# A change to a kernel

A Trainium2 kernel in raw Bass. Each change is traced through the code before it is run; then its result is given, and at the end why.

## The inputs

From the reference program:

~~~python
kernel_name = 'mk_gnn_preln_d2_gnn_r8_7b115a'
~~~

The reference program's inputs, by name, type and shape:

~~~text
x: float32 [12500, 128]
src: int32 [212500]
dst: int32 [212500]
edge_type_8: int32 [212500]
L0_gnn_W_rel: float32 [8, 128, 128]
L0_gnn_W_self: float32 [128, 128]
L0_gnn_b_conv: float32 [128]
L0_gnn_ln1_g: float32 [128]
L0_gnn_ln1_b: float32 [128]
L0_gnn_ln2_g: float32 [128]
L0_gnn_ln2_b: float32 [128]
L0_gnn_W1: float32 [128, 512]
L0_gnn_b1: float32 [512]
L0_gnn_W2: float32 [512, 128]
L0_gnn_b2: float32 [128]
L1_gnn_coeffs_t: float32 [3]
L1_gnn_lin_weight: float32 [3, 128, 128]
L1_gnn_lin_bias: float32 [3, 128]
L1_gnn_att_src: float32 [3, 1, 4, 32]
L1_gnn_att_dst: float32 [3, 1, 4, 32]
~~~

## The kernel

This version passes the check below. Parts that the changes do not touch are left out, as marked.

~~~python
import concourse.bass as bass
import numpy as np
from concourse import mybir
from contextlib import ExitStack
P = 128
N, E, D, R, H = 12500, 212500, 128, 8, 512
HEADS, HC = 4, 32
BLOCKS = -(-N // P)
TAIL_ROWS = N - (BLOCKS - 1) * P
# ... lines 10 to 20 stand in the diff
MAIN = GROUPS - 1
SLOTS = 4
BIG = float(2.0 ** 100)
SLICES = (0, 2, 8, CHUNKS)
# ... lines 25 to 31 stand in the diff
ACT = mybir.ActivationFunctionType
AX = mybir.AxisListType
class Chain:
    def __init__(self, eng, sem, base=0):
        self.eng, self.sem, self.base, self.n = eng, sem, base, 0
    def step(self, ins):
        self.beside(ins)
        self.wait()
    def beside(self, ins):
        self.n += 1
        ins.then_inc(self.sem, 1)
    def wait(self):
        self.eng.wait_ge(self.sem, self.base + self.n)
class Stops:
    def __init__(self, sem):
        self.sem = sem
    def __call__(self, eng):
        eng.sem_inc(self.sem, 1)
RSQRT_STEPS = 3 + 4 * NEWTON
# ... lines 51 to 61 left out
STATS_STEPS = 2 + RSQRT_STEPS + 2
def stats_steps(nc, chain, stop, rows, stats, mv, mean, var, tmp, rstd, shift):
    v = nc.vector
    n = len(rows)
    stop(chain.eng)
    for j, row in enumerate(rows[:-1]):
        v.bn_stats(stats[:, j, :], row)
    chain.step(v.bn_stats(stats[:, n - 1, :], rows[-1]))
    stop(chain.eng)
    for j in range(n - 1):
        v.bn_aggr(mv[:, j, :], stats[:, j, :])
    chain.step(v.bn_aggr(mv[:, n - 1, :], stats[:, n - 1, :]))
    chain.step(v.tensor_copy(var, mv[:, :, 1]))
    rsqrt_steps(nc, chain, rstd, var, tmp)
    chain.step(v.scalar_tensor_tensor(shift, mv[:, :, 0], -1.0, rstd, ALU.mult, ALU.mult))
def build(nc, x, src, dst, typ, W_rel, W_self, b_conv, g1, b1n, g2, b2n, W1, b1, W2, b2,
# ... lines 78 to 82 left out
    with ctx:
        sb = lambda name, shape, dt=f32: ctx.enter_context(nc.sbuf_tensor(name, shape, dt))
        pb = lambda name, shape, dt=f32: ctx.enter_context(nc.psum_tensor(name, shape, dt))
        sem = lambda name: ctx.enter_context(nc.semaphore(name))
        ident = sb("ident", [P, P])
        ident4 = sb("ident4", [P, HEADS, P], bf16)
        iota = sb("iota", [P, P])
        iota1 = sb("iota1", [P, P])
        iota1b = sb("iota1b", [P, P], bf16)
        iotap = sb("iotap", [P, 1])
        upper = sb("upper", [P, P])
        w_all = sb("w_all", [P, R * D + D])
        w1 = sb("w1", [P, H])
        w2 = sb("w2", [P, H // P, D])
        b1col = sb("b1col", [P, H // P])
        wx = sb("wx", [P, XT + HEADS])
        bx = sb("bx", [P, XT + HEADS])
        rows = sb("rows", [P, 4, D])
        cols = sb("cols", [P, 2])
        coef = sb("coef", [P, 3])
        x_res = sb("x_res", [P, BLOCKS + SPARE, D])
        agg = sb("agg", [P, BLOCKS + SPARE, D])
        am = sb("am", [P, BLOCKS + 1, 2 * HEADS])
        idx_all = sb("idx_all", [P, GROUPS + SLOTS, CHUNKS], i32)
# ... lines 107 to 113 stand in the diff
        ways_all = sb("ways_all", [P, GROUPS])
        sel = sb("sel", [P, 2, GROUPS])
        pen = sb("pen", [P, 2, GROUPS])
        plan = sb("plan", [1, GROUPS, 4], i32)
# ... lines 118 to 129 stand in the diff
        rel = sb("rel", [P, CHUNKS])
        dist = sb("dist", [P, CHUNKS])
        low = sb("low", [P, CHUNKS], i16)
        key = sb("key", [P, 2, CHUNKS])
        G = sb("G", [P, SLOTS, CHUNKS, XT])
        onehot = sb("onehot", [P, CHUNKS, P])
        M = sb("M", [P, CHUNKS, HEADS, HD])
# ... lines 137 to 139 left out
        Z = sb("Z", [P, 5, HEADS])
# ... lines 141 to 153 left out
        g_flat = G[:, :, :, :].rearrange("p s a b -> p (s a b)")
# ... lines 155 to 171 stand in the diff
        part = lambda k: g_flat[:, 2 * k * BATCH * D:2 * (k + 1) * BATCH * D].rearrange("p (s b d) -> p s b d", s=2, d=D)
# ... lines 173 to 177 left out
        S = agg_flat[:, 0:(BLOCKS + 1) * XT].rearrange("p (b k) -> p b k", k=XT)
# ... lines 179 to 189 left out
        out_sb = g_flat[:, 0:4 * BATCH * D].rearrange("p (s b d) -> p s b d", s=4, d=D)
# ... lines 191 to 202 stand in the diff
        tables_ready = [sem("tables_ready0"), sem("tables_ready1")]
        idx_ready = [sem("idx_ready0"), sem("idx_ready1")]
        gathered = [[sem(f"gathered{k}_{i}") for i in range(SLOTS)] for k in range(2)]
# ... lines 206 to 218 left out
        fade_asked, fade_ready, z_ready, w_ready, wcol_ready, msg_ready, pick_ready, sum_ps, state_done = (sem(n) for n in (
            "fade_asked", "fade_ready", "z_ready", "w_ready", "wcol_ready", "msg_ready", "pick_ready", "sum_ps", "state_done"))
        rest_free, rest_idx, rest_gathered = sem("rest_free"), sem("rest_idx"), sem("rest_gathered")
# ... lines 222 to 227 stand in the diff
        def load_count(eng):
# ... lines 229 to 237 left out
        block = ctx.enter_context(nc.Block())
# ... lines 239 to 252 stand in the diff
            with sp.Fori(0, BLOCKS // 2) as i:
# ... lines 254 to 273 left out
            for q in range(BATCHES):
                sp.wait_ge(fin_done, q + 1)
                lo = q * BATCH
                nb = BATCH - 1 if q == BATCHES - 1 else BATCH
                sp.dma_start(out[lo * P:(lo + nb) * P, :].rearrange("(b p) d -> p b d", p=P), x_res[:, lo:lo + nb, :]).then_inc(s_out, 16)
            sp.dma_start(out[(BLOCKS - 1) * P:N, :], x_res[0:TAIL_ROWS, BLOCKS - 1, :]).then_inc(s_out, 16)
            sp.wait_ge(s_out, 16 * (BATCHES + 1))
# ... lines 281 to 294 stand in the diff
            g.memset(am[:, :, :], 0.0).then_inc(s_pool, 1)
            g.iota(iota[:, :], pattern=[[1, P]], base=0, channel_multiplier=0,
                   allow_small_or_imprecise_dtypes=True).then_inc(s_pool, 1)
            g.iota(iota1[:, :], pattern=[[1, P]], base=1, channel_multiplier=0,
                   allow_small_or_imprecise_dtypes=True).then_inc(s_pool, 1)
            g.iota(iota1b[:, :], pattern=[[1, P]], base=1, channel_multiplier=0,
# ... lines 301 to 310 stand in the diff
                            pattern=[[1, P]], channel_multiplier=-1).then_inc(s_pool, 1)
# ... lines 312 to 374 left out
            with pool.Fori(0, n) as i:
# ... lines 376 to 378 left out
                gather(xt_table, MAIN % SLOTS, XT, rest_gathered)
# ... lines 380 to 397 stand in the diff
                act.dma_start(cols[:, 1:2], b2n.rearrange("(p o) -> p o", o=1)).then_inc(s_load, 16)
                act.dma_start(b1col[:, :], b1.rearrange("(c p) -> p c", p=P)).then_inc(s_load, 16)
                act.dma_start(linb[:, :], lin_b.rearrange("b o -> o b")).then_inc(s_load, 16)
                act.dma_start(atts[:, 0, :], att_src.rearrange("b q h c -> (q h c) b")).then_inc(s_load, 16)
                act.dma_start(atts[:, 1, :], att_dst.rearrange("b q h c -> (q h c) b")).then_inc(s_load, 16)
            act.sem_inc(xwB_sb, 2)
# ... lines 404 to 427 stand in the diff
                    next_indices(0, i * SLOTS + s, s, i * (16 * CHUNKS) + 16 * CHUNKS)
            act.wait_ge(s_plan, 2)
# ... lines 430 to 516 left out
        @block.vector
# ... lines 518 to 535 stand in the diff
            dve.sem_inc(s_setdve, 1)
# ... lines 537 to 543 stand in the diff
            ch.step(v.tensor_copy(turn, base_all[:, :]))
# ... lines 545 to 599 stand in the diff
            c.step(v.memset(step1[:, :, 0:1], 0.0))
            for k in (1, 2, 4, 8):
                c.beside(v.tensor_copy(step2[:, :, 0:k], step1[:, :, 0:k]))
# ... lines 603 to 609 stand in the diff
            c.step(v.tensor_scalar(step1, step1, -(P - 1) / 2, None, ALU.add))
            c.beside(v.tensor_tensor(step2, step1, step1, ALU.mult))
            c.step(v.tensor_scalar(nkey_all[:, :, :].bitcast(i16), dst16[:, :, :], P - 1, None, ALU.bitwise_and))
# ... lines 613 to 619 stand in the diff
            c.step(v.tensor_scalar(spanc[:, 4:5], spani[:, :], 1.0, None, ALU.add))
# ... lines 621 to 623 left out
            c.step(v.tensor_scalar(spanc[:, 11:12], iotap[0:GROUPS, :], float(MAIN), None, ALU.is_equal))
# ... lines 625 to 635 stand in the diff
            dve.sem_inc(s_plan, 1)
# ... lines 637 to 642 left out
            def add_sums(c, n, g, first, k):
                dve.wait_ge(agg_done, n + 1)
                dve_stop(dve)
                for w in range(2):
                    row = row_of(agg, first + w)
                    c.beside(v.scalar_tensor_tensor(row, banks[4 + k][:, 0:D], sel[:, w, bass.ds(g, 1)], row, ALU.mult, ALU.add))
# ... lines 649 to 654 stand in the diff
                for k in range(2):
# ... lines 656 to 661 left out
            base, RPASS, RHEAD = MAIN * 2, 15, 2
            dve.sem_inc(again_free, 1)
            n = load_count(dve)
            with dve.Fori(0, n) as i:
# ... lines 666 to 694 left out
                dve.sem_inc(again_free, 1)
            dve.wait_ge(idx_ready[0], (MAIN // SLOTS) * SLOTS + SLOTS)
# ... lines 697 to 703 stand in the diff
            def second_stats(c, q, s):
# ... lines 705 to 711 left out
            n0, DENSE = c.n, STATS_STEPS * 3 + 1
            with dve.Fori(0, BATCHES // 2) as i:
                for s in range(2):
# ... lines 715 to 727 left out
                    for j in range(BATCH):
                        dve.wait_ge(xt_ps, q * BATCH + j + 1)
                        dve.wait_ge(s_xt[j % 2], q * (32 * slot_blocks(j % 2)) + (16 + 32 * (j // 2)))
                        v.tensor_tensor(xt_sbuf[:, j % 2, :], banks[4 + 3 * (j % 2)][:, 0:XT + HEADS], bx[:, :], ALU.add).then_inc(xt_sb, 1)
            STEPS = dict(prep=9, scores=2, nodes=11, edges=6, merge=3)
# ... lines 733 to 739 stand in the diff
                c.step(v.tensor_tensor(keyed, in_run[:, k, :, :], nk.rearrange("p (o c) -> p o c", o=1).to_broadcast([P, RUNS, CHUNKS]), ALU.mult))
# ... lines 741 to 777 left out
            def edges(c, n, s, k, late):
# ... lines 779 to 788 left out
                c.step(v.tensor_scalar(z[:, :, :], z2[:, :, :], 0.0, None, ALU.min))
# ... lines 790 to 798 stand in the diff
                for lo, hi in zip(SLICES, SLICES[1:]):
# ... lines 800 to 802 left out
            def merge(c, n, g, first, k):
# ... lines 804 to 809 left out
                for w in range(2):
                    row = S[:, bass.ds(first + w, 1), :].rearrange("p a c -> p (a c)")
# ... lines 812 to 815 left out
            START = STEPS["prep"] * 2 + STEPS["scores"]
# ... lines 817 to 835 left out
            MISSED = STEPS["merge"]
# ... lines 837 to 854 left out
            RPASS, RHEAD = PASS + 16, 2
# ... lines 856 to 897 left out
            for q in range(BATCHES):
                s = q % 4
                lo = q * BATCH
# ... lines 901 to 905 left out
                v.tensor_tensor(x_res[:, lo:lo + BATCH, :], x_res[:, lo:lo + BATCH, :], out_sb[:, s, :, :], ALU.add).then_inc(fin_done, 1)
# ... lines 907 to 929 stand in the diff
                pe.wait_ge(xwA_sb, b + 1)
                pe.wait_ge(xwB_sb, b + 1)
# ... lines 932 to 952 stand in the diff
            t.matmul(banks[2][:, 128:128 + ng], spanc[:, 4:5].to_broadcast([ng, P]), ident[0:ng, 0:ng], start=True, stop=True).then_inc(s_setpe, 1)
            def add_edges(n, s, k, landed):
                pe.wait_ge(*landed)
                pe.wait_ge(oh_ready, n + 1)
                pe_stop(pe)
# ... lines 958 to 965 stand in the diff
            pe.wait_ge(s_plan, 2)
# ... lines 967 to 973 left out
            def up(q, j):
                pe.wait_ge(t_sb, q * (2 * BATCH) + j + 1)
                for c in range(H // P):
                    ins = t.matmul(banks[1 + j % 2][:, c * P:(c + 1) * P], w1[:, c * P:(c + 1) * P], tT[:, j % 2, :], start=True, stop=True)
                ins.then_inc(up_ps, 1)
            with pe.Fori(0, BATCHES // 2) as i:
                for s in range(2):
# ... lines 981 to 984 left out
                    for j in range(BATCH):
# ... lines 986 to 990 left out
                        for c in range(H // P):
                            ins = t.matmul(banks[3 + 3 * (j % 2)][:, 0:P], hid[:, j % 2, c, :], w2[:, c, :], start=(c == 0), stop=(c == H // P - 1))
# ... lines 993 to 1076 left out
~~~

## The check

Each version is built for the chip and then run in the instruction-level simulator with its race detector on. The run must end, and the outputs must be finite and agree with the reference within bounds. A version can fail by a data race, a semaphore race, a deadlock, NaN or inf, wrong values, a read of memory that it has not written, or a refusal by the build. The simulator fills memory that was never written with NaN and refuses most reads of bytes that still belong to an earlier tile.

## Change 1, to the kernel above

~~~diff
--- before.py
+++ after.py
@@ -10,11 +10,13 @@
 CHUNKS = 16
 GROUP = CHUNKS * P
 GROUPS = -(-E // GROUP)
-LAST_FULL = (E - (GROUPS - 1) * GROUP) // CHUNKS
-LAST_REST = (E - (GROUPS - 1) * GROUP) % CHUNKS
 BATCH = 7
 BATCHES = BLOCKS // BATCH
 SPARE = BATCH
+WIDE = 14
+ROUNDS = BLOCKS // WIDE
+TURNS = 3
+FIRST_TURN = 3
 XT = D + HEADS
 HD = HC + 1
 RUNS = 4
@@ -25,7 +27,8 @@
 EPS = 1e-5
 MAGIC = float(0x5F3759DF)
 NEWTON = 3
-assert BLOCKS % BATCH == 0 and GROUPS % SLOTS == 0 and BLOCKS % 2 == 0 and (MAIN - 3) % SLOTS == 0
+LAST = E - (GROUPS - 1) * GROUP
+assert BLOCKS % WIDE == 0 and FIRST_TURN + -(-2 * CHUNKS // TURNS) <= WIDE and BLOCKS % BATCH == 0 and GROUPS % SLOTS == 0 and BLOCKS % 2 == 0 and (MAIN - 3) % SLOTS == 0
 f32, bf16 = mybir.dt.float32, mybir.dt.bfloat16
 i16, i32, u32 = mybir.dt.int16, mybir.dt.int32, mybir.dt.uint32
 ALU = mybir.AluOpType
@@ -107,7 +110,7 @@
         dst16 = sb("dst16", [P, GROUPS, CHUNKS], i16)
         nkey_all = sb("nkey_all", [P, GROUPS, CHUNKS], bf16)
         run_all = sb("run_all", [P, GROUPS, CHUNKS], bf16)
-        span = sb("span", [P, 3, GROUPS])
+        span = sb("span", [P, GROUPS])
         spanc = sb("spanc", [GROUPS, 12])
         spani = sb("spani", [GROUPS, 1], i32)
         base_all = sb("base_all", [P, GROUPS])
@@ -118,12 +121,13 @@
         rest = sb("rest", [1, 4, GROUPS], i32)
         count = sb("count", [1, 1], i32)
         here = sb("here", [1, 1], i32)
-        stats = sb("stats", [P, BATCH, 6])
-        mv = sb("mv", [P, BATCH, 2])
-        var = sb("var", [P, BATCH])
-        tmp = sb("tmp", [P, BATCH])
+        stats = sb("stats", [P, WIDE, 6])
+        mv = sb("mv", [P, WIDE, 2])
+        var = sb("var", [P, WIDE])
+        tmp = sb("tmp", [P, WIDE])
         rstd_all = sb("rstd_all", [P, BLOCKS + SPARE])
         shift_all = sb("shift_all", [P, BLOCKS + SPARE])
+        wide_rstd = sb("wide_rstd", [P, WIDE])
         rstd3 = [sb(f"rstd{k}", [P, BATCH]) for k in range(3)]
         shift3 = [sb(f"shift{k}", [P, BATCH]) for k in range(3)]
         idx = sb("idx", [P, SLOTS, CHUNKS], u32)
@@ -155,17 +159,18 @@
         o_flat = onehot[:, :, :].rearrange("p a b -> p (a b)")
         m_flat = M[:, :, :, :].rearrange("p c h k -> p (c h k)")
         edges2 = lambda flat: flat[:, 0:GROUPS * CHUNKS].rearrange("p (g c) -> p g c", c=CHUNKS)
-        dst_raw = edges2(o_flat).bitcast(i32)
-        typ_raw = edges2(m_flat).bitcast(i32)
-        dst_f = edges2(g_flat)
-        pad = edges2(g_flat[:, GROUPS * CHUNKS:])
-        turn = g_flat[:, 2 * GROUPS * CHUNKS:2 * GROUPS * CHUNKS + GROUPS].bitcast(i32)
-        s_flat = g_flat[:, 2 * GROUPS * CHUNKS + P:]
+        dst_flat, key_flat = o_flat[0:GROUPS, 0:GROUP], m_flat[0:GROUPS, 0:GROUP]
+        dst_raw, src_raw = dst_flat.bitcast(i32), key_flat.bitcast(i32)
+        typ_flat = g_flat[0:GROUPS, 2 * R * D + 4 * D:2 * R * D + 4 * D + GROUP]
+        typ_raw = typ_flat.bitcast(i32)
+        by_chunk = lambda flat, c: flat.rearrange("g (p c) -> g c p", c=CHUNKS)[:, c, :]
+        s_flat = agg[:, BLOCKS + 1:, :].rearrange("p b d -> p (b d)")
         linw = s_flat[:, 0:3 * D].rearrange("p (k d) -> p k d", k=3)
         wcomb = s_flat[:, 3 * D:4 * D]
         a8 = s_flat[:, 4 * D:5 * D + 2 * HEADS]
-        small = s_flat[:, 6 * D:6 * D + 12]
+        small = s_flat[:, 5 * D + 2 * HEADS:5 * D + 2 * HEADS + 12]
         linb, atts, acomb, bcomb = small[:, 0:3], small[:, 3:9].rearrange("p (k b) -> p k b", k=2), small[:, 9:11], small[:, 11:12]
+        turn = s_flat[:, 5 * D + 24:5 * D + 24 + GROUPS].bitcast(i32)
         xw = g_flat[:, 0:2 * R * D].rearrange("p (s n) -> p s n", s=2)
         hs = g_flat[:, 2 * R * D:2 * R * D + 2 * D].rearrange("p (s n) -> p s n", s=2)
         hT = g_flat[:, 2 * R * D + 2 * D:2 * R * D + 4 * D].rearrange("p (s n) -> p s n", s=2)
@@ -191,12 +196,16 @@
         inv = g_flat[:, 4 * BATCH * D:4 * BATCH * D + 4 * BATCH * HEADS].rearrange("p (s b h) -> p s b h", s=4, h=HEADS)
         quad = pb("quad", [P, 2048])
         banks = [quad[:, k * 512:k * 512 + 512] for k in range(4)] + [pb(f"bank{i}", [P, 512])[:, :] for i in range(4, 8)]
+        pick_key = banks[5][:, RUNS * 2 * HEADS:RUNS * 2 * HEADS + 2 * CHUNKS].rearrange("p (k c) -> p k c", k=2)
         node_key = quad[:, 0:GROUPS * CHUNKS].rearrange("p (g c) -> p g c", c=CHUNKS)
         rest_key = quad[:, GROUPS * CHUNKS:(GROUPS + 1) * CHUNKS]
         picks = [onehot[:, :, :], m_flat[:, 0:CHUNKS * P].rearrange("p (a b) -> p a b", b=P)]
-        s_const, s_pool, s_load, s_x, s_edges = (sem(n) for n in ("s_const", "s_pool", "s_load", "s_x", "s_edges"))
+        s_const, s_pool, s_load, s_edges, s_weights, s_rows, s_ident = (sem(n) for n in (
+            "s_const", "s_pool", "s_load", "s_edges", "s_weights", "s_rows", "s_ident"))
+        s_x = [sem("s_x0"), sem("s_x1")]
+        edges_ready, idx_set = sem("edges_ready"), sem("idx_set")
         s_edges_set, s_setpe, s_setdve, s_plan = (sem(n) for n in ("s_edges_set", "s_setpe", "s_setdve", "s_plan"))
-        c_dve = sem("c_dve")
+        c_dve, c_plan = sem("c_dve"), sem("c_plan")
         h_norm, h_ready, hT_ps, hT_sb, xw_ps, xwB_ps, xwA_sb, xwB_sb = (sem(n) for n in (
             "h_norm", "h_ready", "hT_ps", "hT_sb", "xw_ps", "xwB_ps", "xwA_sb", "xwB_sb"))
         s_store = [sem("s_store0"), sem("s_store1")]
@@ -222,6 +231,9 @@
         fin_done, s_out, c_fin = sem("fin_done"), sem("s_out"), sem("c_fin")
         def slot_blocks(k):
             return (BATCH + 1 - k) // 2
+        def turns_of(b):
+            n = (b - FIRST_TURN) * TURNS
+            return [k for k in range(n, n + TURNS) if 0 <= k < 2 * CHUNKS]
         dve_stop, pe_stop, sp_stop, pool_stop, act_stop = (Stops(sem(f"{n}_stop")) for n in ("dve", "pe", "sp", "pool", "act"))
         def load_block(eng, g):
             return eng.value_load(plan[0:1, bass.ds(g, 1), 0:1], min_val=0, max_val=BLOCKS - 1)
@@ -239,14 +251,13 @@
         @block.sync
         def _(sp):
             full = (GROUPS - 1) * GROUP
+            sp.dma_start(w_all[:, 0:R * D].rearrange("p (r e) -> p r e", r=R), W_rel.rearrange("r d e -> d r e")).then_inc(s_weights, 16)
+            sp.dma_start(w_all[:, R * D:], W_self).then_inc(s_weights, 16)
+            sp.dma_start(rows[:, 0, :], b_conv.rearrange("(o d) -> o d", o=1).to_broadcast([P, D])).then_inc(s_rows, 16)
             sp.wait_ge(s_edges_set, 3)
-            for tile, arr in ((dst_raw, dst), (idx_all, src), (typ_raw, typ)):
-                sp.dma_start(tile[:, 0:GROUPS - 1, :],
-                             arr[0:full].rearrange("(g p c) -> p g c", p=P, c=CHUNKS)).then_inc(s_edges, 16)
-                sp.dma_start(tile[0:LAST_FULL, GROUPS - 1, :],
-                             arr[full:full + LAST_FULL * CHUNKS].rearrange("(p c) -> p c", c=CHUNKS)).then_inc(s_edges, 16)
-                sp.dma_start(tile[LAST_FULL:LAST_FULL + 1, GROUPS - 1, 0:LAST_REST],
-                             arr[full + LAST_FULL * CHUNKS:E].rearrange("(p c) -> p c", p=1)).then_inc(s_edges, 16)
+            for tile, arr in ((src_raw, src), (typ_raw, typ), (dst_raw, dst)):
+                sp.dma_start(tile[0:GROUPS - 1, :], arr[0:full].rearrange("(g e) -> g e", e=GROUP)).then_inc(s_edges, 16)
+                sp.dma_start(tile[GROUPS - 1:GROUPS, 0:LAST], arr[full:E].rearrange("(g e) -> g e", g=1)).then_inc(s_edges, 16)
             for k in range(2):
                 sp.sem_inc(s_store[k], 16)
                 sp.sem_inc(s_xt[k], 16)
@@ -281,14 +292,26 @@
         @block.gpsimd
         def _(pool):
             g = nc.gpsimd
-            g.memset(dst_raw[:, GROUPS - 1:, :], -1).then_inc(s_edges_set, 1)
-            g.memset(idx_all[:, GROUPS - 1:, :], 0).then_inc(s_edges_set, 1)
-            g.memset(typ_raw[:, GROUPS - 1:, :], 0).then_inc(s_edges_set, 1)
+            g.memset(ident[:, :], 0.0).then_inc(s_ident, 1)
+            pool.wait_ge(s_ident, 1)
+            g.affine_select(out=ident[:, :], in_=ident[:, :], compare_op=ALU.not_equal, fill=1.0, base=0,
+                            pattern=[[-1, P]], channel_multiplier=1).then_inc(s_ident, 1)
+            pool.wait_ge(s_ident, 2)
+            for tile, fill in ((src_raw, 0), (typ_raw, 0), (dst_raw, -1)):
+                g.memset(tile[96:GROUPS, LAST:], fill).then_inc(s_edges_set, 1)
+            pool.wait_ge(s_edges_set, 3)
             g.memset(x_res[:, BLOCKS - 1:, :], 0.0).then_inc(s_const, 1)
-            g.memset(agg[:, BLOCKS:, :], 0.0).then_inc(s_const, 1)
-            g.memset(rstd_all[:, :], 0.0).then_inc(s_const, 1)
-            g.memset(shift_all[:, :], 0.0).then_inc(s_const, 1)
-            g.memset(ident[:, :], 0.0).then_inc(s_pool, 1)
+            g.memset(agg[:, BLOCKS:BLOCKS + 1, :], 0.0).then_inc(s_const, 1)
+            g.memset(rstd_all[:, BLOCKS:], 0.0).then_inc(s_const, 1)
+            g.memset(shift_all[:, BLOCKS:], 0.0).then_inc(s_const, 1)
+            g.memset(idx_all[:, GROUPS:, :], 0).then_inc(s_const, 1)
+            pool.wait_ge(s_edges, 16 * 6)
+            pool_stop(pool)
+            g.tensor_scalar(key_flat, src_raw, float(R), None, ALU.mult).then_inc(edges_ready, 1)
+            g.tensor_copy(typ_flat, typ_raw).then_inc(edges_ready, 1)
+            pool.wait_ge(edges_ready, 2)
+            g.tensor_tensor(key_flat, key_flat, typ_flat, ALU.add).then_inc(edges_ready, 1)
+            g.tensor_copy(dst_flat, dst_raw).then_inc(edges_ready, 1)
             g.memset(ident4[:, :, :], 0.0).then_inc(s_pool, 1)
             g.memset(upper[:, :], 1.0).then_inc(s_pool, 1)
             g.memset(a8[:, D:], 0.0).then_inc(s_pool, 1)
@@ -301,10 +324,8 @@
                    allow_small_or_imprecise_dtypes=True).then_inc(s_pool, 1)
             g.iota(iotap[:, :], pattern=[[0, 1]], base=0, channel_multiplier=1,
                    allow_small_or_imprecise_dtypes=True).then_inc(s_pool, 1)
-            pool.wait_ge(s_pool, 9)
+            pool.wait_ge(s_pool, 8)
             g.memset(am[:, :, HEADS:], -BIG).then_inc(s_pool, 1)
-            g.affine_select(out=ident[:, :], in_=ident[:, :], compare_op=ALU.not_equal, fill=1.0, base=0,
-                            pattern=[[-1, P]], channel_multiplier=1).then_inc(s_pool, 1)
             g.affine_select(out=ident4[:, :, :], in_=ident4[:, :, :], compare_op=ALU.not_equal, fill=1.0, base=0,
                             pattern=[[0, HEADS], [-1, P]], channel_multiplier=1).then_inc(s_pool, 1)
             g.affine_select(out=upper[:, :], in_=upper[:, :], compare_op=ALU.is_gt, fill=0.0, base=0,
@@ -380,18 +401,17 @@
         @block.scalar
         def _(act):
             a = nc.scalar
-            act.wait_ge(s_const, 4)
             for q in range(BATCHES):
+                if q == BATCHES - 1:
+                    act.wait_ge(s_const, 1)
                 lo, hi = q * BATCH, min((q + 1) * BATCH, BLOCKS - 1)
-                act.dma_start(x_res[:, lo:hi, :], x[lo * P:hi * P, :].rearrange("(b p) d -> p b d", p=P)).then_inc(s_x, 16)
-            act.dma_start(x_res[0:TAIL_ROWS, BLOCKS - 1, :], x[(BLOCKS - 1) * P:N, :]).then_inc(s_x, 16)
-            act.dma_start(w_all[:, 0:R * D].rearrange("p (r e) -> p r e", r=R), W_rel.rearrange("r d e -> d r e")).then_inc(s_load, 16)
-            act.dma_start(w_all[:, R * D:], W_self).then_inc(s_load, 16)
+                act.dma_start(x_res[:, lo:hi, :], x[lo * P:hi * P, :].rearrange("(b p) d -> p b d", p=P)).then_inc(s_x[int(hi > WIDE)], 16)
+            act.dma_start(x_res[0:TAIL_ROWS, BLOCKS - 1, :], x[(BLOCKS - 1) * P:N, :]).then_inc(s_x[1], 16)
             act.dma_start(w1[:, :], W1).then_inc(s_load, 16)
             act.dma_start(w2[:, :, :], W2.rearrange("(c p) d -> p c d", p=P)).then_inc(s_load, 16)
             act.dma_start(linw[:, :, :], lin_w.rearrange("b o i -> o b i")).then_inc(s_load, 16)
-            for k, v in enumerate((b_conv, g1, b1n, b2)):
-                act.dma_start(rows[:, k, :], v.rearrange("(o d) -> o d", o=1).to_broadcast([P, D])).then_inc(s_load, 16)
+            for k, v in enumerate((g1, b1n, b2)):
+                act.dma_start(rows[:, k + 1, :], v.rearrange("(o d) -> o d", o=1).to_broadcast([P, D])).then_inc(s_load, 16)
             act.dma_start(coef[:, :], coeffs.rearrange("(o d) -> o d", o=1).to_broadcast([P, 3])).then_inc(s_load, 16)
             with nc.allow_non_contiguous_dma("small columns"):
                 act.dma_start(cols[:, 0:1], g2.rearrange("(p o) -> p o", o=1)).then_inc(s_load, 16)
@@ -404,24 +424,32 @@
             def norm(b, s):
                 a.activation(hs[:, s, :], x_res[:, bass.ds(b, 1), :].rearrange("p a d -> p (a d)"), ACT.Relu,
                              bias=shift_all[:, bass.ds(b, 1)], scale=rstd_all[:, bass.ds(b, 1)]).then_inc(h_ready, 1)
-            act.wait_ge(h_norm, BATCHES)
+            def evict_high(b, j, pair):
+                s = j % 2
+                act.wait_ge(hT_ps, b + 1)
+                norm(b + 2, s)
+                act.wait_ge(xwB_ps, b + 1)
+                act.wait_ge(s_store[s], pair * 16 + 16)
+                a.copy(xw[:, s, 512:R * D], banks[2 + 3 * s][:, :]).then_inc(xwB_sb, 1)
+            act.wait_ge(h_norm, 1)
+            act.wait_ge(s_const, 4)
             for s in range(2):
                 norm(s, s)
-            with act.Fori(0, BLOCKS // 2) as i:
-                for s in range(2):
-                    b = i * 2 + s
-                    act.wait_ge(hT_ps, b + 1)
-                    norm(b + 2, s)
-                    act.wait_ge(xwB_ps, b + 1)
-                    act.wait_ge(s_store[s], i * 16 + 16)
-                    a.copy(xw[:, s, 512:R * D], banks[2 + 3 * s][:, :]).then_inc(xwB_sb, 1)
+            with act.Fori(0, ROUNDS - 1) as i:
+                for j in range(WIDE):
+                    if j == WIDE - 2:
+                        act.wait_ge(h_norm, i + 2)
+                    evict_high(i * WIDE + j, j, i * (WIDE // 2) + j // 2)
+            for j in range(WIDE):
+                evict_high((ROUNDS - 1) * WIDE + j, j, (ROUNDS - 1) * (WIDE // 2) + j // 2)
             def first_indices(k):
                 for s in range(SLOTS):
                     a.copy(idx[:, s, :], idx_all[:, s, :]).then_inc(idx_ready[k], 1)
             def next_indices(k, gr, s, done):
                 act.wait_ge(gathered[k][s], done)
                 a.copy(idx[:, s, :], idx_all[:, bass.ds(gr + SLOTS, 1), :].rearrange("p a c -> p (a c)")).then_inc(idx_ready[k], 1)
-            act.wait_ge(s_plan, 1)
+            act.wait_ge(idx_set, 1)
+            act.wait_ge(s_const, 5)
             first_indices(0)
             with act.Fori(0, MAIN // SLOTS) as i:
                 for s in range(SLOTS):
@@ -518,18 +546,105 @@
         def _(dve):
             v = nc.vector
             ch = Chain(dve, c_dve)
-            dve.wait_ge(s_edges, 16 * 9)
-            ch.step(v.tensor_copy(dst_f, dst_raw))
-            ch.step(v.tensor_reduce(span[:, 1, :], dst_f, AX.X, ALU.max))
-            ch.step(v.tensor_scalar(pad, dst_f, 0.0, float(1 << 20), ALU.is_lt, ALU.mult))
-            ch.step(v.tensor_tensor(pad, pad, dst_f, ALU.add))
-            ch.step(v.tensor_reduce(span[:, 0, :], pad, AX.X, ALU.min))
-            dve.sem_inc(s_setdve, 1)
-            ch.beside(v.tensor_copy(dst16[:, :, :], dst_f))
-            ch.beside(v.scalar_tensor_tensor(idx_all[:, 0:GROUPS, :], idx_all[:, 0:GROUPS, :], float(R), typ_raw, ALU.mult, ALU.add))
-            dve.wait_ge(s_setpe, 1)
-            ch.step(v.tensor_reduce(spanc[:, 0:1], banks[0][0:GROUPS, 0:P], AX.X, ALU.min))
-            ch.step(v.tensor_reduce(spanc[:, 1:2], banks[0][0:GROUPS, P:2 * P], AX.X, ALU.max))
+            def block_stats(i, j):
+                v.bn_stats(stats[:, j, :], x_res[:, bass.ds(i * WIDE + j, 1), :].rearrange("p a d -> p (a d)"))
+            def rsqrt_head(c):
+                c.step(v.tensor_copy(var[:, :], mv[:, :, 1]))
+                c.step(v.tensor_scalar(tmp[:, :], var[:, :], EPS, None, ALU.add))
+                c.step(v.tensor_scalar(rs.bitcast(i32), tmp[:, :].bitcast(i32), 1, None, ALU.arith_shift_right))
+                c.step(v.tensor_scalar(rs.bitcast(i32), rs.bitcast(i32), -1.0, MAGIC, ALU.mult, ALU.add))
+            def rsqrt_newton(c):
+                c.step(v.tensor_tensor(var[:, :], rs, rs, ALU.mult))
+                c.step(v.tensor_tensor(var[:, :], var[:, :], tmp[:, :], ALU.mult))
+                c.step(v.tensor_scalar(var[:, :], var[:, :], -0.5, 1.5, ALU.mult, ALU.add))
+                c.step(v.tensor_tensor(rs, rs, var[:, :], ALU.mult))
+            def norm_columns(c, i):
+                c.beside(v.tensor_copy(rstd_all[:, bass.ds(i * WIDE, WIDE)], rs))
+                c.step(v.scalar_tensor_tensor(shift_all[:, bass.ds(i * WIDE, WIDE)], mv[:, :, 0], -1.0, rs, ALU.mult, ALU.mult))
+                dve.sem_inc(h_norm, 1)
+            rs = wide_rstd[:, :]
+            WIDE_STEPS = 3 + 4 + 4 * NEWTON + 2
+            c = ch
+            dve.wait_ge(s_x[0], 16 * (WIDE // BATCH))
+            dve_stop(dve)
+            for j in range(WIDE - 1):
+                block_stats(0, j)
+            c.step(v.bn_stats(stats[:, WIDE - 1, :], x_res[:, WIDE - 1, :]))
+            c.beside(v.memset(wide_rstd[:, :], 0.0))
+            c.wait()
+            for j in range(WIDE - 1):
+                v.bn_aggr(mv[:, j, :], stats[:, j, :])
+            c.step(v.bn_aggr(mv[:, WIDE - 1, :], stats[:, WIDE - 1, :]))
+            rsqrt_head(c)
+            for k in range(NEWTON):
+                rsqrt_newton(c)
+            norm_columns(c, 0)
+            assert c.n == WIDE_STEPS, (c.n, WIDE_STEPS)
+            def more_stats(i, j):
+                base = i * WIDE_STEPS + WIDE_STEPS
+                if j < 4:
+                    lo, hi = (0, 4, 8, 12, WIDE)[j:j + 2]
+                    if j == 0:
+                        dve_stop(dve)
+                    for k in range(lo, hi - 1):
+                        block_stats(i + 1, k)
+                    ins = v.bn_stats(stats[:, hi - 1, :], x_res[:, bass.ds((i + 1) * WIDE + hi - 1, 1), :].rearrange("p a d -> p (a d)"))
+                    if j == 3:
+                        Chain(dve, c_dve, base).beside(ins)
+                if j == 4:
+                    dve.wait_ge(c_dve, base + 1)
+                    dve_stop(dve)
+                if j in (4, 5):
+                    for k in range((j - 4) * (WIDE // 2), (j - 3) * (WIDE // 2)):
+                        ins = v.bn_aggr(mv[:, k, :], stats[:, k, :])
+                    Chain(dve, c_dve, base).beside(ins)
+                if j == 6:
+                    dve.wait_ge(c_dve, base + 3)
+                    dve_stop(dve)
+                    rsqrt_head(Chain(dve, c_dve, base + 3))
+                if j in (7, 8, 9):
+                    rsqrt_newton(Chain(dve, c_dve, base + 7 + 4 * (j - 7)))
+                if j == 10:
+                    norm_columns(Chain(dve, c_dve, base + 7 + 4 * NEWTON), i + 1)
+            dve.wait_ge(s_rows, 16)
+            dve.wait_ge(s_x[1], 16 * (BATCHES + 1 - WIDE // BATCH))
+            dve.sem_inc(xwA_sb, 2)
+            def turned(b, s, turns):
+                dve.wait_ge(hT_ps, b + 1)
+                dve_stop(dve)
+                for n, k in enumerate(turns):
+                    piece = banks[7 * s][:, P + n * GROUPS:P + (n + 1) * GROUPS]
+                    ins = v.tensor_copy((idx_all[:, 0:GROUPS, :] if k < CHUNKS else dst16[:, :, :]).rearrange("p g c -> p c g")[:, k % CHUNKS, :], piece)
+                    if k == 2 * CHUNKS - 1:
+                        ins.then_inc(idx_set, 1)
+                v.tensor_copy(hT[:, s, :], banks[7 * s][:, 0:P]).then_inc(hT_sb, 1)
+            def evict_low(b, s, pair):
+                dve.wait_ge(xw_ps, b + 1)
+                dve.wait_ge(s_store[s], pair * 16 + 16)
+                v.tensor_tensor(agg[:, bass.ds(b, 1), :].rearrange("p a d -> p (a d)"), banks[3 + 3 * s][:, 0:D], rows[:, 0, :], ALU.add)
+                v.tensor_copy(xw[:, s, 0:512], banks[1 + 3 * s][:, :]).then_inc(xwA_sb, 1)
+            def low_round(i, j, turns, more, last):
+                if not last:
+                    turned(i * WIDE + j + 1, 1 - j % 2, turns)
+                if more:
+                    more_stats(i, j)
+                evict_low(i * WIDE + j, j % 2, i * (WIDE // 2) + j // 2)
+            turned(0, 0, [])
+            for j in range(WIDE):
+                low_round(0, j, turns_of(j + 1), True, False)
+            with dve.Fori(1, ROUNDS - 1) as i:
+                for j in range(WIDE):
+                    low_round(i, j, [], True, False)
+            for j in range(WIDE):
+                low_round(ROUNDS - 1, j, [], False, j == WIDE - 1)
+            dve.wait_ge(s_pool, 11)
+            ch = Chain(dve, c_plan)
+            ch.beside(v.tensor_reduce(spanc[:, 1:2], dst_flat, AX.X, ALU.max))
+            ch.beside(v.tensor_reduce(spanc[:, 0:1], dst_flat[:, 0:LAST], AX.X, ALU.min))
+            ch.beside(v.tensor_reduce(spanc[:, 4:5], dst_flat[:, LAST:], AX.X, ALU.min))
+            ch.step(v.tensor_scalar(spanc[:, 5:6], iotap[0:GROUPS, :], float(GROUPS - 1), float(1 << 20), ALU.is_equal, ALU.mult))
+            ch.step(v.tensor_tensor(spanc[:, 4:5], spanc[:, 4:5], spanc[:, 5:6], ALU.add))
+            ch.step(v.tensor_tensor(spanc[:, 0:1], spanc[:, 0:1], spanc[:, 4:5], ALU.min))
             ch.step(v.tensor_tensor(spani[:, :], spanc[:, 1:2], spanc[:, 0:1], ALU.subtract))
             ch.step(v.tensor_scalar(spani[:, :], spani[:, :], 7, None, ALU.arith_shift_right))
             ch.step(v.tensor_scalar(spanc[:, 2:3], spani[:, :], 1.0, None, ALU.add))
@@ -537,7 +652,7 @@
             ch.step(v.tensor_copy(spani[:, :], spanc[:, 0:1]))
             ch.step(v.tensor_scalar(spani[:, :], spani[:, :], 7, None, ALU.arith_shift_right))
             ch.step(v.tensor_copy(spanc[:, 3:4], spani[:, :]))
-            dve.wait_ge(s_setpe, 2)
+            dve.wait_ge(s_setpe, 1)
             ch.step(v.tensor_copy(base_all[:, :], banks[1][:, 0:GROUPS]))
             for k in (1, 2):
                 ch.step(v.tensor_copy(plan[:, :, k], banks[1][0:1, k * GROUPS:(k + 1) * GROUPS]))
@@ -545,55 +660,9 @@
             ch.step(v.tensor_scalar(plan[:, :, 0], turn[0:1, :], 7, None, ALU.arith_shift_right))
             dve.sem_inc(s_plan, 1)
             ch.step(v.tensor_scalar(turn, turn, P - 1, None, ALU.bitwise_and))
-            dve.wait_ge(s_pool, 13)
             ch.beside(v.tensor_scalar(sel[:, 0, :], turn, iotap[:, :], None, ALU.is_le))
             ch.step(v.tensor_scalar(sel[:, 1, :], turn, iotap[:, :], None, ALU.is_gt))
             ch.step(v.tensor_scalar(pen[:, :, :], sel[:, :, :], 1.0, BIG, ALU.subtract, ALU.mult))
-            dve.wait_ge(s_load, 16 * 16)
-            dve.wait_ge(s_pool, 13)
-            for dstt, srct in ((wcomb, [linw[:, k, :] for k in range(3)]), (bcomb, [linb[:, k:k + 1] for k in range(3)]),
-                               (acomb[:, 0:1], [atts[:, 0, k:k + 1] for k in range(3)]), (acomb[:, 1:2], [atts[:, 1, k:k + 1] for k in range(3)])):
-                ch.step(v.tensor_scalar(dstt, srct[0], coef[:, 0:1], None, ALU.mult))
-                for k in (1, 2):
-                    ch.step(v.scalar_tensor_tensor(dstt, srct[k], coef[:, k:k + 1], dstt, ALU.mult, ALU.add))
-            ch.step(v.tensor_copy(a8[:, 0:D], ident[:, :]))
-            for k in range(2):
-                for hd in range(HEADS):
-                    ch.step(v.tensor_copy(a8[hd * HC:(hd + 1) * HC, D + k * HEADS + hd:D + k * HEADS + hd + 1],
-                                          acomb[hd * HC:(hd + 1) * HC, k:k + 1]))
-            dve.sem_inc(s_setdve, 1)
-            dve.wait_ge(s_setpe, 3)
-            ch.step(v.tensor_copy(wx[:, :], banks[0][:, 0:XT + HEADS]))
-            ch.step(v.tensor_copy(bx[:, :], banks[1][:, 0:XT + HEADS]))
-            ch.step(v.tensor_tensor(b1col[:, :], b1col[:, :], banks[2][:, 0:H // P], ALU.add))
-            ch.step(v.tensor_scalar(w1[:, :], w1[:, :], cols[:, 0:1], None, ALU.mult))
-            dve.sem_inc(s_setdve, 1)
-            n0 = ch.n
-            dve.wait_ge(s_x, 16 * (BATCHES + 1))
-            dve.wait_ge(s_const, 4)
-            with dve.Fori(0, BATCHES) as q:
-                c = Chain(dve, c_dve, q * STATS_STEPS + n0)
-                stats_steps(nc, c, dve_stop, [x_res[:, bass.ds(q * BATCH + j, 1), :].rearrange("p a d -> p (a d)") for j in range(BATCH)],
-                            stats, mv, None, var[:, :], tmp[:, :], rstd_all[:, bass.ds(q * BATCH, BATCH)], shift_all[:, bass.ds(q * BATCH, BATCH)])
-                dve.sem_inc(h_norm, 1)
-            assert c.n == STATS_STEPS, c.n
-            dve.sem_inc(xwA_sb, 2)
-            def turned(b, s):
-                dve.wait_ge(hT_ps, b + 1)
-                v.tensor_copy(hT[:, s, :], banks[7 * s][:, 0:P]).then_inc(hT_sb, 1)
-            def evict_low(b, s, i):
-                dve.wait_ge(xw_ps, b + 1)
-                dve.wait_ge(s_store[s], i * 16 + 16)
-                v.tensor_tensor(agg[:, bass.ds(b, 1), :].rearrange("p a d -> p (a d)"), banks[3 + 3 * s][:, 0:D], rows[:, 0, :], ALU.add)
-                v.tensor_copy(xw[:, s, 0:512], banks[1 + 3 * s][:, :]).then_inc(xwA_sb, 1)
-            turned(0, 0)
-            with dve.Fori(0, BLOCKS // 2 - 1) as i:
-                for s in range(2):
-                    turned(i * 2 + s + 1, 1 - s)
-                    evict_low(i * 2 + s, s, i)
-            turned(BLOCKS - 1, 1)
-            for s in range(2):
-                evict_low(BLOCKS - 2 + s, s, BLOCKS // 2 - 1)
             c = Chain(dve, c_prep)
             step1, step2 = edges2(o_flat), edges2(m_flat)
             c.beside(v.tensor_tensor(step1[:, :, 1:], dst16[:, :, 1:], dst16[:, :, 0:CHUNKS - 1], ALU.not_equal))
@@ -603,7 +672,7 @@
                 c.step(v.tensor_tensor(step2[:, :, k:], step1[:, :, k:], step1[:, :, 0:CHUNKS - k], ALU.add))
                 step1, step2 = step2, step1
             c.beside(v.tensor_copy(run_all[:, :, :], step1))
-            c.step(v.tensor_reduce(span[:, 2, :], step1, AX.X, ALU.max))
+            c.step(v.tensor_reduce(span[:, :], step1, AX.X, ALU.max))
             dve.sem_inc(s_setdve, 1)
             base_bc = base_all[:, :].rearrange("p (g o) -> p g o", o=1).to_broadcast([P, GROUPS, CHUNKS])
             c.step(v.tensor_tensor(step1, dst16[:, :, :], base_bc, ALU.subtract))
@@ -613,7 +682,7 @@
             c.step(v.scalar_tensor_tensor(step1, step2, P * P / 4.0, nkey_all[:, :, :].bitcast(i16), ALU.is_lt, ALU.mult))
             c.step(v.scalar_tensor_tensor(nkey_all[:, :, :], step2, P * P / 4.0, step1, ALU.is_lt, ALU.add))
             c.beside(v.memset(nkey_all[:, MAIN:, :], 0.0))
-            dve.wait_ge(s_setpe, 4)
+            dve.wait_ge(s_setpe, 2)
             c.step(v.tensor_reduce(spanc[:, 4:5], banks[0][0:GROUPS, 0:P], AX.X, ALU.max))
             c.step(v.tensor_copy(spani[:, :], spanc[:, 4:5]))
             c.step(v.tensor_scalar(spani[:, :], spani[:, :], 2, None, ALU.arith_shift_right))
@@ -625,11 +694,11 @@
             c.step(v.tensor_tensor(spanc[:, 6:7], spanc[:, 6:7], spanc[:, 11:12], ALU.max))
             c.step(v.tensor_tensor(spanc[:, 7:8], spanc[:, 6:7], spanc[:, 5:6], ALU.mult))
             dve.sem_inc(s_setdve, 1)
-            dve.wait_ge(s_setpe, 5)
+            dve.wait_ge(s_setpe, 3)
             c.step(v.tensor_copy(spanc[:, 8:10], banks[0][0:GROUPS, 0:2]))
             c.step(v.tensor_scalar(compact, iota[0:GROUPS, 0:GROUPS], spanc[:, 8:9], spanc[:, 6:7], ALU.is_equal, ALU.mult))
             dve.sem_inc(s_setdve, 1)
-            dve.wait_ge(s_setpe, 6)
+            dve.wait_ge(s_setpe, 4)
             c.beside(v.tensor_copy(rest[:, :, :], banks[1][0:1, 0:4 * GROUPS].rearrange("p (q g) -> p q g", q=4)))
             c.beside(v.tensor_copy(count[:, :], banks[2][0:1, 0:1]))
             c.step(v.tensor_copy(ways_all[:, :], banks[2][:, 128:128 + GROUPS]))
@@ -649,6 +718,27 @@
                 c.wait()
             pick_nodes(row_of(node_key, 0), 0)
             pick_nodes(row_of(node_key, 1), 1)
+            dve.wait_ge(s_load, 16 * 13)
+            ch = Chain(dve, c_plan, ch.n)
+            n0 = ch.n
+            for dstt, srct in ((wcomb, [linw[:, k, :] for k in range(3)]), (bcomb, [linb[:, k:k + 1] for k in range(3)]),
+                               (acomb[:, 0:1], [atts[:, 0, k:k + 1] for k in range(3)]), (acomb[:, 1:2], [atts[:, 1, k:k + 1] for k in range(3)])):
+                ch.step(v.tensor_scalar(dstt, srct[0], coef[:, 0:1], None, ALU.mult))
+                for k in (1, 2):
+                    ch.step(v.scalar_tensor_tensor(dstt, srct[k], coef[:, k:k + 1], dstt, ALU.mult, ALU.add))
+            ch.step(v.tensor_copy(a8[:, 0:D], ident[:, :]))
+            for k in range(2):
+                for hd in range(HEADS):
+                    ch.beside(v.tensor_copy(a8[hd * HC:(hd + 1) * HC, D + k * HEADS + hd:D + k * HEADS + hd + 1],
+                                            acomb[hd * HC:(hd + 1) * HC, k:k + 1]))
+            ch.wait()
+            dve.sem_inc(s_setdve, 1)
+            dve.wait_ge(s_setpe, 5)
+            ch.beside(v.tensor_copy(wx[:, :], banks[6][:, 0:XT + HEADS]))
+            ch.beside(v.tensor_copy(bx[:, :], banks[6][:, XT + HEADS:2 * (XT + HEADS)]))
+            ch.beside(v.tensor_tensor(b1col[:, :], b1col[:, :], banks[6][:, 2 * (XT + HEADS):2 * (XT + HEADS) + H // P], ALU.add))
+            ch.step(v.tensor_scalar(w1[:, :], w1[:, :], cols[:, 0:1], None, ALU.mult))
+            dve.sem_inc(s_setdve, 1)
             def sums_of(g, k):
                 add_sums(Chain(dve, c_group, g * 2), g, g, load_block(dve, g), k)
             with dve.Fori(0, (MAIN - 3) // 2) as i:
@@ -697,7 +787,7 @@
             v.scalar_tensor_tensor(nkey_all[:, :, :], run_all[:, :, :], float(RUNS), nkey_all[:, :, :], ALU.is_lt, ALU.mult).then_inc(c_prep, 1)
             v.tensor_scalar(idx_all[:, :, :], idx_all[:, :, :], 3, None, ALU.arith_shift_right).then_inc(idx_turned, 1)
             def norm_stats(c, q, k, row):
-                stats_steps(nc, c, dve_stop, [row(j) for j in range(BATCH)], stats, mv, None, var[:, :], tmp[:, :], rstd3[k][:, :], shift3[k][:, :])
+                stats_steps(nc, c, dve_stop, [row(j) for j in range(BATCH)], stats, mv[:, 0:BATCH, :], None, var[:, 0:BATCH], tmp[:, 0:BATCH], rstd3[k][:, :], shift3[k][:, :])
                 dve.sem_inc(n_ready[k], 1)
             def first_stats(c, q):
                 norm_stats(c, q, 0, lambda j: agg[:, bass.ds(q * BATCH + j, 1), :].rearrange("p a d -> p (a d)"))
@@ -733,7 +823,7 @@
             PASS = sum(STEPS.values())
             def prepare(c, nk, run, k):
                 c0 = c.n
-                c.beside(v.tensor_copy(key[:, k, :], nk))
+                c.beside(v.tensor_copy(pick_key[:, k, :], nk))
                 c.step(v.tensor_tensor(in_run[:, k, :, :], run.rearrange("p (o c) -> p o c", o=1).to_broadcast([P, RUNS, CHUNKS]),
                                        iota[:, 0:RUNS].rearrange("p (j o) -> p j o", o=1).to_broadcast([P, RUNS, CHUNKS]), ALU.is_equal))
                 c.beside(v.tensor_scalar(off_run[:, k, :, :], in_run[:, k, :, :], 1.0, BIG, ALU.subtract, ALU.mult))
@@ -790,9 +880,8 @@
                 dve.sem_inc(z_ready, 1)
                 assert c.n - c0 == STEPS["edges"]
                 late()
-                for c in range(CHUNKS):
-                    ins = v.tensor_scalar(onehot[:, c, :], iota1[:, :], key[:, k, c:c + 1], None, ALU.is_equal)
-                ins.then_inc(pick_ready, 1)
+                v.tensor_tensor(onehot[:, :, :], iota1[:, :].rearrange("p (o e) -> p o e", o=1).to_broadcast([P, CHUNKS, P]),
+                                pick_key[:, k, :].rearrange("p (c o) -> p c o", o=1).to_broadcast([P, CHUNKS, P]), ALU.is_equal).then_inc(pick_ready, 1)
                 dve.wait_ge(pick_ready, n + 1)
                 dve.wait_ge(w_ready, n + 1)
                 dve_stop(dve)
@@ -907,23 +996,17 @@
         @block.tensor
         def _(pe):
             t = nc.tensor
-            pe.wait_ge(s_pool, 13)
-            pe.wait_ge(s_setdve, 1)
-            t.transpose(banks[0][0:GROUPS, 0:P], span[:, 0, :], ident[:, :])
-            t.transpose(banks[0][0:GROUPS, P:2 * P], span[:, 1, :], ident[:, :]).then_inc(s_setpe, 1)
-            pe.wait_ge(s_setdve, 2)
-            t.matmul(banks[1][:, 0:GROUPS], spanc[:, 0:1].to_broadcast([GROUPS, P]), ident[0:GROUPS, 0:GROUPS], start=True, stop=True)
-            t.matmul(banks[1][:, GROUPS:2 * GROUPS], spanc[:, 2:3].to_broadcast([GROUPS, P]), ident[0:GROUPS, 0:GROUPS], start=True, stop=True)
-            t.matmul(banks[1][:, 2 * GROUPS:3 * GROUPS], spanc[:, 2:3].to_broadcast([GROUPS, P]), upper[0:GROUPS, 0:GROUPS], start=True, stop=True).then_inc(s_setpe, 1)
-            pe.wait_ge(s_setdve, 3)
-            t.matmul(banks[0][:, 0:XT + HEADS], wcomb, a8, start=True, stop=True)
-            t.matmul(banks[1][:, 0:XT + HEADS], bcomb[:, 0:1].to_broadcast([P, P]), a8, start=True, stop=True)
-            for c in range(H // P):
-                ins = t.matmul(banks[2][:, c:c + 1], w1[:, c * P:(c + 1) * P], cols[:, 1:2], start=True, stop=True)
-            ins.then_inc(s_setpe, 1)
-            pe.wait_ge(s_setdve, 4)
-            def turn_rows(b, s):
+            pe.wait_ge(s_ident, 2)
+            pe.wait_ge(s_weights, 32)
+            pe_stop(pe)
+            def turn_rows(b, s, turns):
                 pe.wait_ge(h_ready, b + 1)
+                if turns:
+                    pe.wait_ge(edges_ready, 4)
+                    pe_stop(pe)
+                for n, k in enumerate(turns):
+                    t.transpose(banks[7 * s][:, P + n * GROUPS:P + (n + 1) * GROUPS], by_chunk(key_flat if k < CHUNKS else dst_flat, k % CHUNKS),
+                                ident[0:GROUPS, 0:GROUPS])
                 t.transpose(banks[7 * s][:, 0:P], hs[:, s, :], ident[:, :]).then_inc(hT_ps, 1)
             def products(b, s):
                 pe.wait_ge(hT_sb, b + 1)
@@ -932,21 +1015,32 @@
                 t.matmul(banks[2 + 3 * s][:, :], hT[:, s, :], w_all[:, 512:1024], start=True, stop=True).then_inc(xwB_ps, 1)
                 t.matmul(banks[1 + 3 * s][:, :], hT[:, s, :], w_all[:, 0:512], start=True, stop=True)
                 t.matmul(banks[3 + 3 * s][:, 0:D], hT[:, s, :], w_all[:, R * D:], start=True, stop=True).then_inc(xw_ps, 1)
-            turn_rows(0, 0)
-            with pe.Fori(0, BLOCKS // 2 - 1) as i:
-                for s in range(2):
-                    turn_rows(i * 2 + s + 1, 1 - s)
-                    products(i * 2 + s, s)
-            turn_rows(BLOCKS - 1, 1)
-            for s in range(2):
-                products(BLOCKS - 2 + s, s)
+            turn_rows(0, 0, [])
+            for j in range(WIDE):
+                turn_rows(j + 1, (j + 1) % 2, turns_of(j + 1))
+                products(j, j % 2)
+            with pe.Fori(1, ROUNDS - 1) as i:
+                for j in range(WIDE):
+                    turn_rows(i * WIDE + j + 1, (j + 1) % 2, [])
+                    products(i * WIDE + j, j % 2)
+            for j in range(WIDE):
+                b = (ROUNDS - 1) * WIDE + j
+                if j + 1 < WIDE:
+                    turn_rows(b + 1, (j + 1) % 2, [])
+                products(b, j % 2)
             ng = GROUPS
             pe.wait_ge(xwB_sb, BLOCKS + 2)
-            pe.wait_ge(s_setdve, 5)
-            t.transpose(banks[0][0:ng, 0:P], span[:, 2, :], ident[:, :]).then_inc(s_setpe, 1)
-            pe.wait_ge(s_setdve, 6)
+            pe.wait_ge(s_pool, 11)
+            pe.wait_ge(s_setdve, 1)
+            pe_stop(pe)
+            t.matmul(banks[1][:, 0:GROUPS], spanc[:, 0:1].to_broadcast([GROUPS, P]), ident[0:GROUPS, 0:GROUPS], start=True, stop=True)
+            t.matmul(banks[1][:, GROUPS:2 * GROUPS], spanc[:, 2:3].to_broadcast([GROUPS, P]), ident[0:GROUPS, 0:GROUPS], start=True, stop=True)
+            t.matmul(banks[1][:, 2 * GROUPS:3 * GROUPS], spanc[:, 2:3].to_broadcast([GROUPS, P]), upper[0:GROUPS, 0:GROUPS], start=True, stop=True).then_inc(s_setpe, 1)
+            pe.wait_ge(s_setdve, 2)
+            t.transpose(banks[0][0:ng, 0:P], span[:, :], ident[:, :]).then_inc(s_setpe, 1)
+            pe.wait_ge(s_setdve, 3)
             t.matmul(banks[0][0:ng, 0:2], upper[0:ng, 0:ng], spanc[:, 6:8], start=True, stop=True).then_inc(s_setpe, 1)
-            pe.wait_ge(s_setdve, 7)
+            pe.wait_ge(s_setdve, 4)
             for q, col in enumerate((10, 3, 5, 9)):
                 t.matmul(banks[1][0:1, q * ng:(q + 1) * ng], spanc[:, col:col + 1], compact, start=True, stop=True)
             t.matmul(banks[2][0:1, 0:1], spanc[:, 6:7], ones[0:ng, :], start=True, stop=True)
@@ -958,8 +1052,17 @@
                 for c in range(CHUNKS):
                     ins = t.matmul(banks[4 + k][:, 0:D], picks[k][:, c, :], G[:, s, c, 0:D], start=(c == 0), stop=(c == CHUNKS - 1))
                 ins.then_inc(agg_done, 1)
-            for g in range(3):
+            for g in range(2):
                 add_edges(g, g, g % 2, (gathered[0][g], 16 * CHUNKS))
+            pe.wait_ge(s_setdve, 5)
+            pe_stop(pe)
+            t.matmul(banks[6][:, 0:XT + HEADS], wcomb, a8, start=True, stop=True)
+            t.matmul(banks[6][:, XT + HEADS:2 * (XT + HEADS)], bcomb[:, 0:1].to_broadcast([P, P]), a8, start=True, stop=True)
+            for c in range(H // P):
+                ins = t.matmul(banks[6][:, 2 * (XT + HEADS) + c:2 * (XT + HEADS) + c + 1], w1[:, c * P:(c + 1) * P], cols[:, 1:2], start=True, stop=True)
+            ins.then_inc(s_setpe, 1)
+            pe.wait_ge(s_setdve, 6)
+            add_edges(2, 2, 0, (gathered[0][2], 16 * CHUNKS))
             with pe.Fori(0, (MAIN - 3) // SLOTS) as i:
                 for s in range(SLOTS):
                     add_edges(i * SLOTS + s + 3, (s + 3) % SLOTS, (s + 1) % 2, (gathered[0][(s + 3) % SLOTS], i * (16 * CHUNKS) + 16 * CHUNKS * (1 + (s + 3) // SLOTS)))
~~~

### Trace

1. Hunks in order.
- Constants: WIDE=14, ROUNDS=7, TURNS=3, FIRST_TURN=3, LAST=212500-103*2048=1556; GROUPS=104, BLOCKS=98.
- `span` becomes 2-D; stats tiles widen to WIDE; new `wide_rstd`.
- Edge arrays are staged as [104, 2048] in `o_flat`, `m_flat`, `g_flat`; `s_flat` moves into `agg` blocks 99..104.
- `pick_key` in `banks[5]`; new semaphores `s_x[0..1]`, `s_weights`, `s_rows`, `s_ident`, `edges_ready`, `idx_set`, `c_plan`.
- SP: weight loads, 6 edge DMAs.
- Pool: `ident` first, tail memsets, edge key arithmetic; `s_pool` total 13 to 11.
- ACT: `x` loads split over two semaphores; eviction loop by rounds.
- DVE: stats interleaved with eviction, transposed edges copied out, plan moved later, weight folding moved later.
- `prepare`/`edges` use `pick_key`.
- PE: edge transposes into `banks[0]`/`banks[7]`, plan matmuls later, folding into `banks[6]`.

2. Sizes. `onehot` holds 16*128=2048 floats; `M` holds 16*4*33=2112, at least 2048. `typ_flat` spans columns 2560..4607 of `g_flat` (8448 wide), past `xw` (0..2047), `hs` and `hT` (2048..2559). `s_flat` has 6*128=768 floats; `small` ends at 660, `turn` spans 664..767. Transpose pieces end at 128+3*104=440 of 512; `banks[6]` use ends at 2*136+4=276. All fit.

3. Counts. `s_load`: w1, w2, linw, 3 rows, coef, then 2 cols, b1col, linb, 2 atts = 13, matching `16 * 13`; the old 16 less `w_all` twice and `b_conv` gives 13 too. `s_pool`: ident4, upper, a8, am, four iotas = 8, then am, ident4, upper = 11. `s_edges`: 6 DMAs, waited at the total. `s_x[0]`: q=0 (hi=7) and q=1 (hi=14) give 32 = `16 * (WIDE // BATCH)`. `s_x[1]`: 12 batches plus the tail = 13 = `BATCHES + 1 - 2`. Every DMA wait is at a full total.

4. Partial waits on `s_const` and `edges_ready`. `act.wait_ge(s_const, 1)`, 4 and 5 count Pool memsets. The Trainium skill, page "PSUM — Partial Sum Buffer", states that the GpSimd queue is strict FIFO, and all five increments come from Pool instructions, each of 1. The wait at 1 then stands for the `x_res` memset, 4 for `shift_all`, 5 for `idx_all`. `pool.wait_ge(edges_ready, 2)` is the total at that point, since the later two increments follow the wait. The tail memset writes partitions 96..103, columns 1556 on; SP waits `s_edges_set` 3 before overwriting rows 96..102.

5. First stats round. Steps: bn_stats 1, memset 2, `c.wait()`, bn_aggr 3, head 7, Newton 19, columns 21 = WIDE_STEPS. `more_stats(i)`: base 21i+21; j=3 gives +1, j=4 +2, j=5 +3, head +7, Newton +19, columns +21. For i=0 it runs 21 to 42; i=5 ends at 147 and fills columns 84..97. The next round's `bn_stats` overwrites `stats` after the `base + 3` wait on bn_aggr, and `mv` is rewritten after the `c.step` of `norm_columns`. Consistent.

6. `h_norm`. ACT waits 1 before blocks 0, 1. In trip i, j=12 norms block 14i+14 and waits `i + 2`, which DVE raises at j=10 of round i. Can that lock? DVE round i, j=10 needs `hT_ps` for block 14i+11, whose norm ACT issued at j=9, before its wait. No cycle. The last round norms blocks 98, 99: `x_res`, `rstd_all[:, BLOCKS:]`, `shift_all[:, BLOCKS:]` are covered by `s_const` 4.

7. Edge transposes. `turns_of(b)` for b=3..13 gives k=0..31; PE and DVE both call `turns_of(j + 1)`, slot parity (j+1)%2 against 1-j%2, equal. Is bank reuse ordered? `turn_rows(b+1)` follows `products(b-1)`, which waits `hT_sb` b; that increment sits on the `hT` copy of block b-1, the last DVE read of that bank, issued after the piece copies. Source writes are covered by `edges_ready` 4. Keys reach 12499*8+7=99999, exact in fp32. `dst` values up to 12499 and -1 fit i16. Edge g*2048+p*16+c lands at [p, g, c], the old layout. `idx_set` sits on k=31, after all `idx_all` copies. Closed by `hT_sb`.

8. Plan reductions. `dst_flat` is read by DVE after `hT_ps` waits that follow PE's `edges_ready` wait. Row 103's tail of -1 plus 2^20 loses the min; other rows add 0. Values match the old min and max. `step1 = edges2(o_flat)` overwrites after stepped waits, and PE's reads of `key_flat` ended before `hT_ps` 14. The bump of `s_setdve` at line 535 is 1, `span` 2, then 3, 4, folding 5, 6; `s_setpe` 1 plan, 2, 3, 4, 5 folding. Both sides agree.

9. PE plan matmuls write `banks[1]`: last DVE read of it is in `evict_low`, followed by stepped chain waits before `s_setdve` 1. `banks[0]` transpose follows `s_setdve` 2. ACT reads are covered by `xwB_sb` BLOCKS+2.

10. Does `s_flat` inside `agg` collide? `add_sums` touches `first + w`, at most 98, the block still zeroed. `linw`, `linb`, `atts` arrive by ACT DMA, with no Pool memset over blocks 99+ any more; `a8[:, D:]` is zeroed under `s_pool` 11, which DVE waits on. Columns 660..663 stay unwritten. `second_stats` look-ahead or the finish may read spare blocks; lines 705-727 and 901-905 are left out. `S` spans 99*132=13068 floats, reaching block 102; its base `agg_flat` is left out, and its use comes after the folding, `turn` and `a8` are consumed.

11. Gathers into `G` versus staging. ACT now starts `first_indices(0)` on `idx_set`, but only after its own eviction loop ends; the gather's waits against the `xw` stores (lines 312-374) are left out. `typ_flat` was consumed on Pool before `edges_ready` 3.

12. Folding. DVE does two `pick_nodes`, folds, raises 5; PE has done `add_edges` 0, 1 (needs `oh_ready` 1, 2), then folds into `banks[6]`, last read by `evict_low` s=1. Several `start=True` matmuls share the bank with no accumulation, and a start clears bits, not data. `w1` is scaled after `s_setpe` 5. `add_edges(2)` waits `s_setdve` 6, raised before `sums_of`. `c_plan` continues from `ch.n`. The `a8` slices start at 0, 32, 64, 96, disjoint from each other, after the stepped `ident` copy.

13. `pick_key` in PSUM. Columns 32..63 of `banks[5]`, past RUNS*2*HEADS=32. The write is fp32, a 4-byte PSUM write; the `is_equal` has one PSUM input, `iota1` in SBUF. Can PE write `banks[5]` in the attention phase while DVE touches `pick_key`? The offset suggests PE fills columns 0..31; those matmuls and their waits, and the body of `prepare` past line 740, are left out. In `edges`, `late()` precedes the read, and its content is not printed. Any other reader of `key`, no longer written, is likewise not printed.

14. Weighing. No printed line gives a certain fault: counts, bank reuse and staging all close. The riskiest new printed access is the edge transposes into `banks[0]`/`banks[7]`, closed by `pe.wait_ge(hT_sb, b + 1)` in `products`. The open risks are a bank conflict on `banks[5]` and reads of spare `agg` blocks, both resting on omitted lines. The forecast is a pass, with a race the likeliest alternative.

Verdict before the run: it passes the check (chance of passing: 62 in 100).

### Result

The version read memory that it had not written, or went out of bounds.

~~~text
RuntimeError: Attempt to read data for sbuf tensor agg (id: 23) accessed memory that's partially uninitialized
~~~

## Trying a fix

Step 10 found it: `agg` is the tensor named, and columns 660..663 of `s_flat` lie in block 104, likely read by `first_stats` running one batch ahead. Zeroing blocks 99..104 after `s_setpe` 5 restores what the old memset gave, once folding has finished with them.

~~~diff
--- before.py
+++ after.py
@@ -735,4 +735,5 @@
             dve.sem_inc(s_setdve, 1)
             dve.wait_ge(s_setpe, 5)
+            ch.beside(v.memset(agg[:, BLOCKS + 1:, :], 0.0))
             ch.beside(v.tensor_copy(wx[:, :], banks[6][:, 0:XT + HEADS]))
             ch.beside(v.tensor_copy(bx[:, :], banks[6][:, XT + HEADS:2 * (XT + HEADS)]))
~~~

The memset covers all six spare blocks. PE has finished reading `wcomb`, `bcomb` and `a8` at `s_setpe` 5, and DVE's uses of `turn` and `small` are waited. The extra `c_plan` increment is counted by `ch` and awaited by the following step. The remaining risks are a reader of the gap before the folding and a second fault, such as one around `pick_key`, in lines that are left out. Chance of passing: 77 in 100.

The patched version passed the check.

The check now passes, which confirms that the uninitialized read of `agg` is gone and that no second fault stops the run; the patched version was not run on a chip. It cures the fault: the spare blocks hold zeros again and no part of the change is given up. The new memset covers six of the seven spare blocks, not all of them; block 98 is still zeroed by `g.memset(agg[:, BLOCKS:BLOCKS + 1, :], 0.0)`. A memset of `s_flat` columns 660..663 alone was another place, untested. Naming `first_stats` as the reader guesses at left-out calls.

## Why change 1 failed

The check decides the case: most reads that touch a byte never written are refused, this one too, even where most of the row is written. Before the change `g.memset(agg[:, BLOCKS:, :], 0.0)` gave every spare byte a writer, and `s_flat` lay in `g_flat`. After it, block 104 is written only through the views of `s_flat`, which leave columns 660..663 without a writer. Harm on a chip is not settled. Only blocks 0..97 are stored, so likely only the checker objects, but the consumers of the statistics are not printed.

The trace in hindsight. Step 10 held the fault and let it go. It wrote "`second_stats` look-ahead or the finish may read spare blocks" and never visited `first_stats`, printed in the diff, whose rows come straight from `agg` by `q * BATCH + j`.

The question left open was whether blocks 99..104 had a whole-row reader. Three printed facts pointed to one: `SPARE = BATCH`, the shape `[P, BLOCKS + SPARE, D]`, and the memset that, before it was narrowed, zeroed exactly one batch of spare blocks.

Step 14 listed spare reads as an open risk yet ranked a race above them and forecast a pass. Its sentence that staging closes is false for the scratch staged in `s_flat`, whose gap step 10 had already found. The `banks[5]` conflict feared in step 13 did not show: the patched version leaves `pick_key` as it was and passes with the race detector on. The semaphore counts of steps 3, 5 and 8 recount correctly, although the bump that step 8 places at line 535 is line 536.

To carry over. When a change narrows a memset over padding blocks and reuses them as scratch, add up the scratch views to find the gaps. Then follow every reader that indexes the parent tensor by block, look-ahead trips included, to see whether it reaches a gap or relied on the zeros.
